# Reordering the final pair's FFN and the tail unit: steps interleaved into the last edge chunks on the tensor engine, and the scalar engine's step order at the end

A Trainium2 kernel in raw Bass, reviewed for correctness before it was run.

## The reference

~~~python
import numpy as np
import jax
import jax.numpy as jnp
def _softmax(x, axis=-1):
    return jax.nn.softmax(x, axis=axis)
def _gelu(x):
    return jax.nn.gelu(x, approximate=True)
def _silu(x):
    return jax.nn.silu(x)
def _sigmoid(x):
    return jax.nn.sigmoid(x)
def _layernorm(x, axis=-1, eps=1e-05):
    m = jnp.mean(x, axis=axis, keepdims=True)
    v = jnp.var(x, axis=axis, keepdims=True)
    return (x - m) / jnp.sqrt(v + eps)
def _scatter_add(tgt, idx, src, axis=0):
    return tgt.at[idx].add(src)
def _segment_sum(src, seg, n):
    return jax.ops.segment_sum(src, seg, n)
kernel_name = 'mk_gnn_ffn_d1_gnn_r32_29fac0'
def setup_inputs(seed: int=0):
    np.random.seed(seed)
    _w = jnp.asarray
    def _rec_inputs():
        import jax
        import jax.numpy as jnp
        _gk = jax.random.key(seed)
        x = -0.0002117 + 1 * jax.random.normal(jax.random.fold_in(_gk, 1), (3125, 256), jnp.float32)
        src = jax.random.randint(jax.random.fold_in(_gk, 2), (50000,), 0, 3125, jnp.int32)
        dst = jax.random.randint(jax.random.fold_in(_gk, 3), (50000,), 0, 3125, jnp.int32)
        _o = jnp.argsort(dst, stable=True)
        src = src[_o]
        dst = dst[_o]
        edge_weight = jax.random.uniform(jax.random.fold_in(_gk, 12), (50000,), jnp.float32, 0.0, 1)
        return (x, src, dst, edge_weight)
    x, src, dst, edge_weight = _rec_inputs()
    def _L0_gnn_setup():
        import jax, jax.numpy as jnp
        import numpy as np
        N_NODES = 3125
        N_EDGES = 100000
        IN_FEATS = 256
        OUT_FEATS = 256
        key = jax.random.key(seed)
        k1, k2, k3, k4, k5, k6 = jax.random.split(key, 6)
        features = jax.random.normal(k1, (N_NODES, IN_FEATS), dtype=jnp.float32)
        edge_src = jax.random.randint(k2, (N_EDGES,), 0, N_NODES, dtype=jnp.int64)
        edge_dst = jnp.sort(jax.random.randint(k3, (N_EDGES,), 0, N_NODES, dtype=jnp.int64))
        edge_weight = jax.random.uniform(k4, (N_EDGES,), dtype=jnp.float32)
        bound = 1.0 / np.sqrt(IN_FEATS)
        W = jax.random.uniform(k5, (OUT_FEATS, IN_FEATS), dtype=jnp.float32, minval=-bound, maxval=bound)
        b = jax.random.uniform(k6, (OUT_FEATS,), dtype=jnp.float32, minval=-bound, maxval=bound)
        return {'features': features, 'edge_src': edge_src, 'edge_dst': edge_dst, 'edge_weight': edge_weight, 'W': W, 'b': b}
    _L0_gnn_all = _L0_gnn_setup()
    _L0_gnn_in = {k: v for k, v in _L0_gnn_all.items() if k in ('W', 'b')}
    del _L0_gnn_all
    def _L0_ffn_setup():
        import jax, jax.numpy as jnp
        import numpy as np
        B, A = (128, 8)
        IN, OUT = (256, 256)
        SH1, SH2 = (256, 128)
        EH1, EH2 = (128, 64)
        E, TOPK = (4, 2)
        def _shared_mlp(x, W1, b1, W2, b2, W3, b3):
            h = jax.nn.relu(x @ W1 + b1)
            h = jax.nn.relu(h @ W2 + b2)
            return h @ W3 + b3
        def _experts_mlp(x, eW1, eb1, eW2, eb2, eW3, eb3):
            h = jax.nn.relu(jnp.einsum('baf,efh->ebah', x, eW1) + eb1[:, None, None, :])
            h = jax.nn.relu(jnp.einsum('ebah,ehg->ebag', h, eW2) + eb2[:, None, None, :])
            o = jnp.einsum('ebag,ego->ebao', h, eW3) + eb3[:, None, None, :]
            return jnp.moveaxis(o, 0, -1)
        key = jax.random.key(seed)
        ks = jax.random.split(key, 16)
        s = 0.05
        return {'x': jax.random.normal(ks[0], (B, A, IN), jnp.float32), 'sW1': jax.random.normal(ks[1], (IN, SH1), jnp.float32) * s, 'sb1': jnp.zeros((SH1,), jnp.float32), 'sW2': jax.random.normal(ks[2], (SH1, SH2), jnp.float32) * s, 'sb2': jnp.zeros((SH2,), jnp.float32), 'sW3': jax.random.normal(ks[3], (SH2, OUT), jnp.float32) * s, 'sb3': jnp.zeros((OUT,), jnp.float32), 'eW1': jax.random.normal(ks[4], (E, IN, EH1), jnp.float32) * s, 'eb1': jnp.zeros((E, EH1), jnp.float32), 'eW2': jax.random.normal(ks[5], (E, EH1, EH2), jnp.float32) * s, 'eb2': jnp.zeros((E, EH2), jnp.float32), 'eW3': jax.random.normal(ks[6], (E, EH2, OUT), jnp.float32) * s, 'eb3': jnp.zeros((E, OUT), jnp.float32), 'gW': jax.random.normal(ks[7], (IN, E), jnp.float32) * s, 'gb': jnp.zeros((E,), jnp.float32)}
    _L0_ffn_all = _L0_ffn_setup()
    _L0_ffn_in = {k: v for k, v in _L0_ffn_all.items() if k in ('sW1', 'sb1', 'sW2', 'sb2', 'sW3', 'sb3', 'eW1', 'eb1', 'eW2', 'eb2', 'eW3', 'eb3', 'gW', 'gb')}
    del _L0_ffn_all
    return {'x': x, 'src': src, 'dst': dst, 'edge_weight': edge_weight, 'L0_gnn_W': _L0_gnn_in['W'], 'L0_gnn_b': _L0_gnn_in['b'], 'L0_ffn_sW1': _L0_ffn_in['sW1'], 'L0_ffn_sb1': _L0_ffn_in['sb1'], 'L0_ffn_sW2': _L0_ffn_in['sW2'], 'L0_ffn_sb2': _L0_ffn_in['sb2'], 'L0_ffn_sW3': _L0_ffn_in['sW3'], 'L0_ffn_sb3': _L0_ffn_in['sb3'], 'L0_ffn_eW1': _L0_ffn_in['eW1'], 'L0_ffn_eb1': _L0_ffn_in['eb1'], 'L0_ffn_eW2': _L0_ffn_in['eW2'], 'L0_ffn_eb2': _L0_ffn_in['eb2'], 'L0_ffn_eW3': _L0_ffn_in['eW3'], 'L0_ffn_eb3': _L0_ffn_in['eb3'], 'L0_ffn_gW': _L0_ffn_in['gW'], 'L0_ffn_gb': _L0_ffn_in['gb']}
def reference(x, src, dst, edge_weight, L0_gnn_W, L0_gnn_b, L0_ffn_sW1, L0_ffn_sb1, L0_ffn_sW2, L0_ffn_sb2, L0_ffn_sW3, L0_ffn_sb3, L0_ffn_eW1, L0_ffn_eb1, L0_ffn_eW2, L0_ffn_eb2, L0_ffn_eW3, L0_ffn_eb3, L0_ffn_gW, L0_ffn_gb):
    import jax
    import jax.numpy as jnp
    def _L0_gnn_ref(features, edge_src, edge_dst, edge_weight, W, b):
        import jax, jax.numpy as jnp
        import numpy as np
        N_NODES = 3125
        N_EDGES = 100000
        IN_FEATS = 256
        OUT_FEATS = 256
        msgs = features[edge_src] * edge_weight[:, None]
        agg = jax.ops.segment_sum(msgs, edge_dst, num_segments=N_NODES, indices_are_sorted=True)
        return jnp.einsum('ni,oi->no', agg, W) + b
    def _L0_ffn_ref(x, sW1, sb1, sW2, sb2, sW3, sb3, eW1, eb1, eW2, eb2, eW3, eb3, gW, gb):
        import jax, jax.numpy as jnp
        import numpy as np
        B, A = (128, 8)
        IN, OUT = (256, 256)
        SH1, SH2 = (256, 128)
        EH1, EH2 = (128, 64)
        E, TOPK = (4, 2)
        def _shared_mlp(x, W1, b1, W2, b2, W3, b3):
            h = jax.nn.relu(x @ W1 + b1)
            h = jax.nn.relu(h @ W2 + b2)
            return h @ W3 + b3
        def _experts_mlp(x, eW1, eb1, eW2, eb2, eW3, eb3):
            h = jax.nn.relu(jnp.einsum('baf,efh->ebah', x, eW1) + eb1[:, None, None, :])
            h = jax.nn.relu(jnp.einsum('ebah,ehg->ebag', h, eW2) + eb2[:, None, None, :])
            o = jnp.einsum('ebag,ego->ebao', h, eW3) + eb3[:, None, None, :]
            return jnp.moveaxis(o, 0, -1)
        all_out = _experts_mlp(x, eW1, eb1, eW2, eb2, eW3, eb3)
        shared = _shared_mlp(x, sW1, sb1, sW2, sb2, sW3, sb3)
        gates = jax.nn.softmax(x @ gW + gb, axis=-1)
        topv, topi = jax.lax.top_k(gates, TOPK)
        topw = jax.nn.softmax(topv, axis=-1)
        sel = jnp.take_along_axis(all_out, topi[:, :, None, :], axis=-1)
        gated = jnp.sum(sel * topw[:, :, None, :], axis=-1)
        return shared + gated
    x = x + _L0_gnn_ref(_layernorm(x, axis=-1), src, dst, edge_weight, L0_gnn_W, L0_gnn_b)
    x = x + _L0_ffn_ref(_layernorm(x, axis=-1)[None], L0_ffn_sW1, L0_ffn_sb1, L0_ffn_sW2, L0_ffn_sb2, L0_ffn_sW3, L0_ffn_sb3, L0_ffn_eW1, L0_ffn_eb1, L0_ffn_eW2, L0_ffn_eb2, L0_ffn_eW3, L0_ffn_eb3, L0_ffn_gW, L0_ffn_gb)[0]
    return x
_drawn_inputs = setup_inputs
def setup_inputs(seed=0):
    import zlib
    import numpy as np
    out = dict(_drawn_inputs(seed))
    spreads = {'L0_ffn_sb1': (0.0, 0.671),
     'L0_ffn_sb2': (0.0, 0.318),
     'L0_ffn_sb3': (0.0, 0.1),
     'L0_ffn_eb1': (0.0, 0.8),
     'L0_ffn_eb2': (0.0, 0.794),
     'L0_ffn_eb3': (0.0, 0.1),
     'L0_ffn_gb': (0.0, 0.615)}
    factors = {}
    for name, (base, spread) in spreads.items():
        noise = np.random.default_rng([zlib.crc32(name.encode()), seed]).standard_normal(out[name].shape)
        drawn = base * np.exp(spread * noise) if base else spread * noise
        out[name] = jnp.asarray(drawn.astype(out[name].dtype))
    for name, factor in factors.items():
        out[name] = (out[name] * factor).astype(out[name].dtype)
    return out
~~~

## The kernel before

This version passed the check below.

Parts that the change does not touch are left out, as marked.

~~~python
from contextlib import ExitStack
import concourse.bass as bass
from concourse import mybir
P = 128
F32 = mybir.dt.float32
BF16 = mybir.dt.bfloat16
I32 = mybir.dt.int32
ALU = mybir.AluOpType
ACT = mybir.ActivationFunctionType
AX_X = mybir.AxisListType.X
LN_EPS = 1e-5
N_NODES, N_EDGES, D = 3125, 50000, 256
KD = D // P
N_TILES = -(-N_NODES // P)
TAIL = N_NODES - (N_TILES - 1) * P
PAIR = 2 * P
N_PAIRS = N_NODES // PAIR
N_CHUNKS = -(-N_EDGES // P)
TAIL_EDGES = N_EDGES - (N_CHUNKS - 1) * P
STEP = 8
BATCH = 8
PER_PAIR = PAIR // STEP
BATCHES = PER_PAIR // BATCH
COLS = -(-N_CHUNKS // BATCH) * BATCH
MARGIN = 44
WINDOW = STEP + 2 * MARGIN
LAST_CHUNKS = N_CHUNKS - N_PAIRS * PER_PAIR
LONE, END = N_PAIRS - 1, N_PAIRS
LOW = -(-MARGIN // STEP)
CARRY = STEP * LOW + MARGIN
SUMS = PAIR + CARRY
END_CHUNK = -(-(P + MARGIN) // STEP)
E = 4
H1 = 6
GEN = 4
# ... lines 36 to 40 left out
def build(nc, x, ends, ends_tail, wgt, wgt_tail, gnn_wt, gnn_b, sw1, ew1, b1,
          sw2, ew2, b2, sw3, ew3, b3, gate_w, gate_b, out, force_general=False):
    table = nc.dram_tensor("normalised_rows", [N_NODES, D], F32)
    with ExitStack() as ctx:
        def sb(name, shape, dt=F32):
            return ctx.enter_context(nc.sbuf_tensor(name, shape, dt))
        def bank(name):
            return ctx.enter_context(nc.psum_tensor(name, [P, 512], F32))
        def sem(name):
            return ctx.enter_context(nc.semaphore(name))
# ... lines 51 to 131 left out
        agg_ps = [ctx.enter_context(nc.psum_tensor(f"agg{k}_ps", [P, KD, 512], F32)) for k in range(2)]
# ... lines 133 to 141 left out
        LG = 0
        MT = P
# ... lines 144 to 192 left out
        ROWS_AFTER = 3
        N_LOADS = 16
# ... lines 195 to 254 left out
        @block.gpsimd
        def _(pool):
            pool.iota(starts[:, :], pattern=[[STEP, COLS]], base=-MARGIN, channel_multiplier=0,
                      allow_small_or_imprecise_dtypes=True).then_inc(s_const, 1)
            pool.iota(iota[:, :], pattern=[[1, P]], base=0, channel_multiplier=0,
                      allow_small_or_imprecise_dtypes=True).then_inc(s_const, 1)
            pool.memset(ident[:, :], 0.0).then_inc(s_const, 1)
            pool.memset(before[:, :, :], 1.0).then_inc(s_const, 1)
            pool.memset(owner[:, :, :], 1.0).then_inc(s_const, 1)
            pool.wait_ge(s_const, 5)
            pool.affine_select(out=ident[:, :], in_=ident[:, :], compare_op=ALU.not_equal, fill=1.0,
                               base=0, pattern=[[-1, P]], channel_multiplier=1).then_inc(s_const, 1)
            pool.affine_select(out=before[:, :, :], in_=before[:, :, :], compare_op=ALU.is_gt,
                               fill=0.0, base=0, pattern=[[1, E], [-1, E]],
                               channel_multiplier=0).then_inc(s_const, 1)
            pool.affine_select(out=owner[:, :, :], in_=owner[:, :, :], compare_op=ALU.is_ge,
                               fill=0.0, base=0, pattern=[[P, 2], [1, P]],
                               channel_multiplier=-64).then_inc(s_const, 1)
            pool.wait_ge(s_const, 8)
            pool.affine_select(out=owner[:, :, :], in_=owner[:, :, :], compare_op=ALU.is_ge,
                               fill=0.0, base=63, pattern=[[-P, 2], [-1, P]],
                               channel_multiplier=64).then_inc(s_const, 1)
            pool.wait_ge(s_src, 1)
            for j in range(PER_PAIR):
                pool.indirect_dma_start(
                    rows[:, j, :], None, x[:, :],
                    bass.IndirectOffsetOnAxis(ap=src_now[:, 0, j:j + 1], axis=0)
                ).then_inc(s_rows[j], 16)
            pool.wait_ge(s_table, 16 * len(groups))
            pool.wait_ge(s_flag, 1)
            def gather_pair(i, parity, chunks=PER_PAIR):
                pool.wait_ge(s_staged, i + 1)
                pool.sem_inc(s_held["pool"], 1)
                for j in range(chunks):
                    if j % BATCH == 0:
                        pool.wait_ge(s_used[j // BATCH], i)
                        pool.sem_inc(s_held["pool"], 1)
                    pool.indirect_dma_start(
                        rows[:, j, :], None, table[:, :],
                        bass.IndirectOffsetOnAxis(ap=src_now[:, parity, j:j + 1], axis=0)
                    ).then_inc(s_rows[j], 16)
            with pool.If(pool.value_load(flag[0:1, 0:1], min_val=0, max_val=1)):
                pool.wait_ge(s_row_normed, 1)
                with pool.Fori(0, COLS // GEN) as g:
                    pool.wait_ge(s_gen_idx, g + 1)
                    pool.sem_inc(s_held["pool"], 1)
                    for j in range(GEN):
                        pool.indirect_dma_start(
                            rows[:, j, :], None, table[:, :],
                            bass.IndirectOffsetOnAxis(ap=src_now[:, 1, j:j + 1], axis=0)
                        ).then_inc(s_gen_rows[j], 16)
            with pool.Else():
                gather_pair(1, 1)
                with pool.Fori(2, N_PAIRS, 2) as i:
                    gather_pair(i, 0)
                    gather_pair(i + 1, 1)
                gather_pair(N_PAIRS, 0, LAST_CHUNKS)
        @block.scalar
        def _(act):
            act.wait_ge(s_pad, 2)
            act.dma_start(ends_all[0:TAIL_EDGES, N_CHUNKS - 1:N_CHUNKS, :],
                          ends_tail).then_inc(s_edges, 16)
            act.dma_start(w_all[0:TAIL_EDGES, N_CHUNKS - 1:N_CHUNKS], wgt_tail).then_inc(s_edges, 16)
            act.wait_ge(s_pad, 7)
            def normalise_rows(b):
                c = slice(b * BATCH, (b + 1) * BATCH)
                act.wait_ge(s_row_var, b + 1)
                act.activation(row_std[:, c], row_mv[:, c, 1], ACT.Sqrt,
                               bias=eps[:, :]).then_inc(s_row_std, 1)
                act.wait_ge(s_row_shift, b + 1)
                for j in range(b * BATCH, (b + 1) * BATCH):
                    last = act.activation(rows[:, j, :], rows[:, j, :], ACT.Identity,
                                          bias=row_shift[:, j:j + 1], scale=row_rstd[:, j:j + 1])
                last.then_inc(s_row_normed, 1)
            for g, (t0, n) in enumerate(groups):
                r = P if n == 4 else TAIL
                act.wait_ge(s_var0, g + 1)
                act.activation(std0[0:r, t0:t0 + n], mv0[0:r, t0:t0 + n, 1], ACT.Sqrt,
                               bias=eps[0:r, :]).then_inc(s_std0, 1)
                act.wait_ge(s_shift0, g + 1)
                for t in range(t0, t0 + min(n, 3)):
                    last = act.activation(xn_all[0:r, t, :], x_sb[0:r, t, :], ACT.Identity,
                                          bias=shift0[0:r, t:t + 1], scale=rstd0[0:r, t:t + 1])
                last.then_inc(s_normed, 1)
                if g == ROWS_AFTER - 1:
                    normalise_rows(0)
            def copy_sums(q, parity):
                act.wait_ge(s_summed, q + 1)
                if not (isinstance(q, int) and q == 0):
                    act.wait_ge(s["lin"], q)
                n = PAIR if isinstance(q, int) and q == END else SUMS
                act.activation(sums[parity][:, :, 0:n], agg_ps[parity][:, :, 0:n],
                               ACT.Copy).then_inc(s_copied, 1)
            def ffn_steps(q):
                _, T, tok, u = unit(q)
                used = set_is_used(q)
                n = q + 1
                def deviation():
                    act.wait_ge(s["var"], n)
                    act.activation(u.std[:, 0:T], u.mv[:, 0:T, 1], ACT.Sqrt,
                                   bias=eps[:, :]).then_inc(s["std"], 1)
                def copy_turned():
                    act.wait_ge(s["turned"], n)
                    if used:
                        act.wait_ge(s_l1[2], q)
                    act.activation(u.xt[:, :, 0:tok], by_half(u.mid_ps)[:, :, 0:tok],
                                   ACT.Copy).then_inc(s["xt"], 1)
                def gates_exp():
                    act.wait_ge(s["low"], n)
                    act.activation(u.ex[:, 0:T, :], u.low[:, 0:T, :], ACT.Exp).then_inc(s["ex"], 1)
                def weights_exp():
                    act.wait_ge(s["glow"], n)
                    act.activation(u.gex[:, 0:T, :], u.glow[:, 0:T, :], ACT.Exp).then_inc(s["gex"], 1)
                def relu1(k):
                    if k == 0 and used:
                        act.wait_ge(s["l2"], q)
                    act.wait_ge(s_l1[k], n)
                    for m in (2 * k, 2 * k + 1):
                        last = act.activation(u.h1[:, m, 0:tok],
                                              by_half(u.hid_ps[k % 2])[:, m % 2, 0:tok],
                                              ACT.Relu, bias=b1_sb[:, m:m + 1])
                    last.then_inc(s[("h1a", "h1b", "h1")[k]], 1)
                def relu2():
                    act.wait_ge(s["l2"], n)
                    if used:
                        act.wait_ge(s["end"], q)
                    act.activation(u.h2[:, 0, 0:tok], u.hid_ps[1][:, 0:tok], ACT.Relu,
                                   bias=b2_sb[:, 0:1])
                    for k in range(2):
                        last = act.activation(u.h2[:, 1 + k, 0:tok],
                                              by_half(u.hid_ps[0])[:, k, 0:tok],
                                              ACT.Relu, bias=b2_sb[:, 1 + k:2 + k])
                    last.then_inc(s["h2"], 1)
                return (deviation, copy_turned, gates_exp, lambda: relu1(0), weights_exp,
                        lambda: relu1(1), lambda: relu1(2), relu2)
            def ffn(q):
                for step in ffn_steps(q):
                    step()
            act.wait_ge(s_flag, 1)
            with act.If(act.value_load(flag[0:1, 0:1], min_val=0, max_val=1)):
                ffn(0)
                with act.Fori(1, LONE) as q:
                    ffn(q)
                ffn(LONE)
                ffn(END)
            with act.Else():
                for b in range(1, BATCHES):
                    normalise_rows(b)
                copy_sums(0, 0)
                ffn(0)
                with act.Fori(1, LONE - 1, 2) as q:
                    copy_sums(q, 1)
                    ffn(q)
                    copy_sums(q + 1, 0)
                    ffn(q + 1)
                copy_sums(LONE, 1)
                std_a, xt_a, ex_a, h1a_a, gex_a, h1b_a, h1_a, h2_a = ffn_steps(LONE)
                std_b, xt_b, ex_b, h1a_b, gex_b, h1b_b, h1_b, h2_b = ffn_steps(END)
                for step in (std_a,
                             lambda: copy_sums(END, 0),
                             xt_a,
                             std_b,
                             h1a_a,
                             ex_a,
                             h1b_a,
                             gex_a,
                             h1_a,
                             xt_b,
                             h2_a,
                             ex_b,
                             h1a_b,
                             gex_b,
                             h1b_b,
                             h1_b,
                             h2_b):
                    step()
        @block.tensor
        def _(pe):
            pe.wait_ge(s_const, 9)
            pe.wait_ge(s_away, 1)
            pe.transpose(sets[0].mid_ps[0:1, 0:P], away_max[:, :], ident[:, :]).then_inc(s_away_t, 1)
            pe.wait_ge(s_flag, 1)
            pe.wait_ge(s_pad, 7)
            def clear(parity):
                for k in range(KD):
                    pe.matmul(agg_ps[parity][:, k, 0:SUMS], zero_l[:, :], zero_r[:, 0:SUMS],
                              start=True, stop=False, skip_group_check=True)
            def add_chunk(j, parity, first_node):
                skip = max(-first_node, 0)
                for k in range(KD):
                    last = pe.matmul(agg_ps[parity][:, k, first_node + skip:first_node + WINDOW],
                                     rows[:, j, k * P:(k + 1) * P], select[:, j, skip:],
                                     start=False, stop=False, skip_group_check=True)
                return last
            def ffn(q, ready, sums_q):
                tile, T, tok, u = unit(q)
                used = set_is_used(q)
                n = q + 1
                rows_of = [min(tok - t * P, P) for t in range(T)]
                def linear():
                    if isinstance(q, int) and q == 0:
                        pe.wait_ge(s_w, 16 * N_LOADS)
                    pe.wait_ge(ready[0], ready[1])
                    if used:
                        pe.wait_ge(s["y"], q)
                    for t in range(T):
                        for k in range(KD):
                            last = pe.matmul(u.tok_ps[:, t * D:(t + 1) * D],
                                             sums_q[:, k, t * P:(t + 1) * P],
                                             gnn_wt_sb[:, k, :], start=(k == 0), stop=(k == KD - 1))
                    last.then_inc(s["lin"], 1)
                def turn():
                    pe.wait_ge(s["xn"], n)
                    if used:
                        pe.wait_ge(s["mixt"], q)
                    for t in range(T):
                        for k in range(KD):
                            last = pe.transpose(u.mid_ps[:, k * PAIR + t * P:k * PAIR + (t + 1) * P],
                                                u.xn[:, t, k * P:(k + 1) * P], ident[:, :])
                    last.then_inc(s["turned"], 1)
                def logits():
                    pe.wait_ge(s["xt"], n)
                    for t in range(T):
                        for k in range(KD):
                            last = pe.matmul(u.mid_ps[0:rows_of[t], LG + t * E:LG + (t + 1) * E],
                                             u.xt[:, k, t * P:t * P + rows_of[t]], gate_w_sb[:, k, :],
                                             start=(k == 0), stop=(k == KD - 1))
                    last.then_inc(s["logits"], 1)
                def layer1(b):
                    if b == 2:
                        pe.wait_ge(s["h1a"], n)
                    elif used:
                        pe.wait_ge(s["h2"], q)
                    for m in (2 * b, 2 * b + 1):
                        for k in range(KD):
                            w = sw1_sb[:, k, m * P:(m + 1) * P] if m < 2 else ew1_sb[:, k, m - 2, :]
                            last = pe.matmul(by_half(u.hid_ps[b % 2])[:, m % 2, 0:tok], w, u.xt[:, k, 0:tok],
                                             start=(k == 0), stop=(k == KD - 1))
                    last.then_inc(s_l1[b], 1)
                def layer2():
                    pe.wait_ge(s["h1"], n)
                    for k in range(KD):
                        pe.matmul(u.hid_ps[1][:, 0:tok], sw2_sb[:, k, :], u.h1[:, k, 0:tok],
                                  start=(k == 0), stop=(k == KD - 1))
                    for e in range(E):
                        last = pe.matmul(by_half(u.hid_ps[0])[:, e // 2, 0:tok], ew2_sb[:, e, :],
                                         u.h1[:, 2 + e, 0:tok], start=(e % 2 == 0), stop=(e % 2 == 1))
                    last.then_inc(s["l2"], 1)
                def turn_gates():
                    pe.wait_ge(s["mix"], n)
                    for t in range(T):
                        last = pe.transpose(u.mid_ps[0:E + 1, MT + t * P:MT + (t + 1) * P],
                                            u.mix[:, t, :], ident[:, :])
                    last.then_inc(s["mix_turned"], 1)
                def spread():
                    pe.wait_ge(s["mixt"], n)
                    pe.wait_ge(s["x1"], n)
                    for k in range(2):
                        last = pe.matmul(by_half(u.tok_ps)[:, k, 0:tok], owner[:, k, :],
                                         u.mix_t[:, 0:tok], start=True, stop=True)
                    last.then_inc(s["spread"], 1)
                def layer3():
                    pe.wait_ge(s["mixed"], n)
                    for t in range(T):
                        o = u.tok_ps[0:rows_of[t], t * D:(t + 1) * D]
                        c = slice(t * P, t * P + rows_of[t])
                        pe.matmul(o, u.h2[:, 0, c], sw3_sb[:, :], start=True, stop=False)
                        for k in range(2):
                            pe.matmul(o, u.h2[:, 1 + k, c], ew3_sb[:, k, :], start=False, stop=False)
                        last = pe.matmul(o, u.mix_t[:, c], b3_sb[:, :], start=False, stop=True)
                    last.then_inc(s["end"], 1)
                return (linear, turn, logits, lambda: layer1(0), lambda: layer1(1),
                        lambda: layer1(2), turn_gates, layer2, spread, layer3)
            def pair(i, parity):
                first = isinstance(i, int) and i == 0
                last_pair = isinstance(i, int) and i == LONE
                steps = {}
                if not first:
                    alone = isinstance(i, int) and i == 1
                    lin, trn, lgt, l1a, l1b, l1c, tgt, l2, spr, l3 = ffn(
                        i - 1, (s_copied, 1) if alone else (s_combined, i - 1), sums[1 - parity])
                    steps = {10: [lin], 15: [trn], 18: [lgt, l1a], 19: [l1b], 20: [l1c],
                             23: [l2], 26: [tgt], 28: [spr], 31: [l3]}
                    if last_pair:
                        steps = {8: [lin], 13: [trn], 16: [lgt, l1a], 17: [l1b], 18: [l1c],
                                 22: [tgt, l2], 24: [spr], 28: [l3]}
                for j in range(PER_PAIR):
                    if j % BATCH == 0:
                        pe.wait_ge(s_select[j // BATCH], i + 1)
                    if not first:
                        pe.wait_ge(s_rows[j], 16 * (i + 1))
                    elif j % BATCH == 0:
                        pe.wait_ge(s_row_normed, j // BATCH + 1)
                    begin = STEP * j - MARGIN
                    if not first and j < LOW:
                        last = add_chunk(j, 1 - parity, begin + PAIR)
                    elif last_pair and j >= END_CHUNK:
                        last = add_chunk(j, 1 - parity, begin - P)
                    else:
                        last = add_chunk(j, parity, begin)
                    if j % BATCH == BATCH - 1:
                        last.then_inc(s_used[j // BATCH], 1)
                    elif j == LOW - 1 and not first or j == END_CHUNK - 1 and last_pair:
                        last.then_inc(s_summed, 1)
                    if j == 2 * BATCH:
                        if not first:
                            pe.wait_ge(s_copied, i)
                        clear(1 - parity)
                    for step in steps.get(j, []):
                        step()
            def last_chunks(steps):
                pe.wait_ge(s_select[0], END + 1)
                for j in range(LAST_CHUNKS):
                    for step in steps.get(j, []):
                        step()
                    pe.wait_ge(s_rows[j], 16 * (END + 1))
                    last = add_chunk(j, 0, STEP * j - MARGIN + P)
                last.then_inc(s_summed, 1)
            with pe.If(pe.value_load(flag[0:1, 0:1], min_val=0, max_val=1)):
                with pe.Fori(0, COLS // GEN) as g:
                    for j in range(GEN):
                        pe.wait_ge(s_gen_rows[j], 16 * (g + 1))
                    pe.sem_inc(s_held["pe"], 1)
                    with pe.Fori(0, N_TILES) as t:
                        step = g * N_TILES + t + 1
                        pe.wait_ge(s_gen_sel, step)
                        for k in range(KD):
                            for j in range(GEN):
                                last = pe.matmul(agg_ps[0][:, k, 0:P],
                                                 rows[:, j, k * P:(k + 1) * P],
                                                 gen_select[:, j, :],
                                                 start=(j == 0), stop=(j == GEN - 1))
                        last.then_inc(s_gen_sum, 1)
                def run(q):
                    for step in ffn(q, (s_combined, q + 1), sums[0]):
                        step()
                run(0)
                with pe.Fori(1, LONE) as q:
                    run(q)
                run(LONE)
                run(END)
            with pe.Else():
                clear(0)
                pair(0, 0)
                pair(1, 1)
                with pe.Fori(2, LONE - 1, 2) as i:
                    pair(i, 0)
                    pair(i + 1, 1)
                pair(LONE - 1, 0)
                pair(LONE, 1)
                lin_a, trn_a, lgt_a, l1a_a, l1b_a, l1c_a, tgt_a, l2_a, spr_a, l3_a = ffn(
                    LONE, (s_combined, LONE), sums[1])
                lin_b, trn_b, lgt_b, l1a_b, l1b_b, l1c_b, tgt_b, l2_b, spr_b, l3_b = ffn(
                    END, (s_combined, END), sums[0])
                last_chunks({1: [lin_a], 6: [trn_a]})
                for step in (lin_b,
                             lgt_a,
                             l1a_a,
                             l1b_a,
                             l1c_a,
                             trn_b,
                             l2_a,
                             lgt_b,
                             l1a_b,
                             tgt_a,
                             l1b_b,
                             spr_a,
                             l1c_b,
                             tgt_b,
                             l2_b,
                             spr_b,
                             l3_a,
                             l3_b):
                    step()
        @block.vector
        def _(dve):
            dve.memset(x_sb[:, N_TILES - 1, :], 0.0).then_inc(s_x_pad, 1)
            dve.memset(ends_all[:, N_CHUNKS - 1:COLS, :], N_NODES - 1).then_inc(s_pad, 1)
            dve.memset(w_all[:, N_CHUNKS - 1:COLS], 0.0).then_inc(s_pad, 1)
            dve.memset(ew2_sb[:, :, :], 0.0).then_inc(s_pad, 1)
            dve.memset(zero_l[:, :], 0.0).then_inc(s_pad, 1)
            dve.memset(zero_r[:, :], 0.0).then_inc(s_pad, 1)
            for u in sets:
                last = dve.memset(u.mix[:, :, :], 1.0)
            last.then_inc(s_pad, 1)
            dve.memset(eps[:, :], LN_EPS).then_inc(s_pad, 1)
            def stage(i, parity, n=PER_PAIR):
                if not (isinstance(i, int) and i < 2):
                    dve.wait_ge(s_used[BATCHES - 1], i - 1)
                c = bass.ds(i * PER_PAIR, n)
                if not (isinstance(i, int) and i == 0):
                    dve.tensor_copy(src_now[:, parity, 0:n], src_all[:, c])
                dve.tensor_copy(rel_now[:, parity, 0:n], rel_all[:, c])
                dve.tensor_copy(w_now[:, parity, 0:n], w_all[:, c]).then_inc(s_staged, 1)
            def selectors(i, b, parity):
                if b == 0:
                    dve.wait_ge(s_staged, i + 1)
                if not (isinstance(i, int) and i == 0):
                    dve.wait_ge(s_used[b], i)
                for j in range(b * BATCH, (b + 1) * BATCH):
                    last = dve.tensor_scalar(select[:, j, :], iota[:, 0:WINDOW],
                                             rel_now[:, parity, j:j + 1], w_now[:, parity, j:j + 1],
                                             ALU.is_equal, ALU.mult)
                last.then_inc(s_select[b], 1)
            dve.wait_ge(s_ends, 16)
            dve.tensor_copy(src_now[:, 0, :], src_all[:, 0:PER_PAIR]).then_inc(s_src, 1)
            def statistics(g):
                t0, n = groups[g]
                r = P if n == 4 else TAIL
                dve.wait_ge(s_x[g], 16)
                for t in range(t0, t0 + n):
                    last = dve.bn_stats(stats0[0:r, t, :], x_sb[0:r, t, :])
                last.then_inc(s_stats0, 1)
                dve.wait_ge(s_stats0, g + 1)
                for t in range(t0, t0 + n):
                    last = dve.bn_aggr(mv0[0:r, t, :], stats0[0:r, t, :])
                last.then_inc(s_var0, 1)
            def reciprocals(g):
                t0, n = groups[g]
                r = P if n == 4 else TAIL
                dve.wait_ge(s_std0, g + 1)
                dve.reciprocal(rstd0[0:r, t0:t0 + n], std0[0:r, t0:t0 + n]).then_inc(s_rstd0, 1)
                dve.wait_ge(s_rstd0, g + 1)
                dve.scalar_tensor_tensor(out=shift0[0:r, t0:t0 + n], in0=mv0[0:r, t0:t0 + n, 0],
                                         scalar=-1.0, in1=rstd0[0:r, t0:t0 + n],
                                         op0=ALU.mult, op1=ALU.mult).then_inc(s_shift0, 1)
                if n == 4:
                    t = t0 + 3
                    dve.tensor_scalar(xn_all[:, t, :], x_sb[:, t, :], mv0[:, t, 0:1],
                                      rstd0[:, t:t + 1], ALU.subtract,
                                      ALU.mult).then_inc(s_normed_v, 1)
            def edge_tables():
                dve.wait_ge(s_edges, 16 * 3)
                dve.wait_ge(s_const, 9)
                dve.tensor_copy(dst_f[:, :], dst_i).then_inc(s_edge, 1)
                dve.wait_ge(s_edge, 1)
                dve.tensor_tensor(rel_all[:, :], dst_f[:, :], starts[:, :], ALU.subtract).then_inc(s_edge, 1)
                dve.wait_ge(s_edge, 2)
                dve.tensor_scalar(away[:, :], rel_all[:, :], (WINDOW - 1) / 2, None,
                                  ALU.subtract).then_inc(s_edge, 1)
                dve.wait_ge(s_edge, 3)
                dve.tensor_reduce(away_max[:, :], away[:, :], AX_X, ALU.max,
                                  apply_absolute_value=True).then_inc(s_away, 1)
            def choose_path():
                dve.wait_ge(s_away_t, 1)
                dve.tensor_reduce(farthest[:, :], sets[0].mid_ps[0:1, 0:P], AX_X, ALU.max).then_inc(s_away, 1)
                dve.wait_ge(s_away, 2)
                dve.tensor_scalar(flag[:, :], farthest[:, :], -1.0 if force_general else WINDOW / 2, None,
                                  ALU.is_gt).then_inc(s_flag, 1)
            def row_statistics(b):
                c = slice(b * BATCH, (b + 1) * BATCH)
                for j in range(b * BATCH, (b + 1) * BATCH):
                    dve.wait_ge(s_rows[j], 16)
                    last = dve.bn_stats(row_stats[:, j, :], rows[:, j, :])
                last.then_inc(s_row_stats, 1)
                dve.wait_ge(s_row_stats, b + 1)
                for j in range(b * BATCH, (b + 1) * BATCH):
                    last = dve.bn_aggr(row_mv[:, j, :], row_stats[:, j, :])
                last.then_inc(s_row_var, 1)
                dve.wait_ge(s_row_std, b + 1)
                dve.reciprocal(row_rstd[:, c], row_std[:, c]).then_inc(s_row_rstd, 1)
                dve.wait_ge(s_row_rstd, b + 1)
                dve.scalar_tensor_tensor(out=row_shift[:, c], in0=row_mv[:, c, 0], scalar=-1.0,
                                         in1=row_rstd[:, c], op0=ALU.mult,
                                         op1=ALU.mult).then_inc(s_row_shift, 1)
            edge_tables()
            statistics(0)
            for g in range(1, len(groups)):
                statistics(g)
                reciprocals(g - 1)
                if g == ROWS_AFTER:
                    row_statistics(0)
                    choose_path()
                    stage(0, 0)
                    selectors(0, 0, 0)
            reciprocals(len(groups) - 1)
            dve.wait_ge(s_flag, 1)
            def add_bias(q):
                if isinstance(q, int) and q == 0:
                    dve.wait_ge(s_w, 16 * N_LOADS)
                    dve.wait_ge(s_normed, len(groups))
                tile, T, _, _ = unit(q)
                xq = x_sb[:, bass.ds(tile, T), :]
                dve.tensor_tensor(xq, xq, gnn_b_sb[:, :].unsqueeze(1).to_broadcast([P, T, D]),
                                  ALU.add).then_inc(s_resid, 1)
            def ffn(q):
                tile, T, tok, u = unit(q)
                used = set_is_used(q)
                n = q + 1
                def residual():
                    dve.wait_ge(s_resid, n)
                    dve.wait_ge(s["lin"], n)
                    if used:
                        dve.wait_ge(s["y"], q)
                    dve.tensor_tensor(u.x1[:, 0:T, :], by_half(u.tok_ps)[:, 0:T, :],
                                      x_sb[:, bass.ds(tile, T), :], ALU.add).then_inc(s["x1"], 1)
                    dve.wait_ge(s["x1"], n)
                    for t in range(T):
                        last = dve.bn_stats(u.stats[:, t, :], u.x1[:, t, :])
                    last.then_inc(s["stats"], 1)
                    dve.wait_ge(s["stats"], n)
                    dve.sem_inc(s_held["dve"], 1)
                    for t in range(T):
                        last = dve.bn_aggr(u.mv[:, t, :], u.stats[:, t, :])
                    last.then_inc(s["var"], 1)
                    dve.wait_ge(s["std"], n)
                    dve.reciprocal(u.rstd[:, 0:T], u.std[:, 0:T]).then_inc(s["rstd"], 1)
                    dve.wait_ge(s["rstd"], n)
                    if used:
                        dve.wait_ge(s["turned"], q)
                    for t in range(T):
                        last = dve.tensor_scalar(u.xn[:, t, :], u.x1[:, t, :], u.mv[:, t, 0:1],
                                                 u.rstd[:, t:t + 1], ALU.subtract, ALU.mult)
                    last.then_inc(s["xn"], 1)
                def route():
                    R = slice(0, P), slice(0, T)
                    each = [P, T, E]
                    two = [P, T, E, E]
                    def wide(v):
                        return v[R].unsqueeze(2).to_broadcast(each)
# ... lines 775 to 933 left out
def kernel(x, src, dst, edge_weight, L0_gnn_W, L0_gnn_b, L0_ffn_sW1, L0_ffn_sb1, L0_ffn_sW2,
# ... lines 935 to 958 left out
    for name, a in zip(names, laid):
        a = np.ascontiguousarray(a)
        arrays[f"in_{name}"] = a
        args.append(nc.dram_tensor(f"in_{name}", a.shape, mybir.dt.from_np(a.dtype),
                                   kind="ExternalInput").ap())
    out = nc.dram_tensor("out", (N_NODES, D), F32, kind="ExternalOutput").ap()
# ... lines 965 to 967 left out
~~~

## The change

The tail of the fast path should keep the tensor engine busy while the last seven edge chunks are gathered. The last full pair's linear step and transposes start earlier among those chunks, and its gate logits and first layer-1 block are brought in before the seventh chunk. On the scalar engine the second softmax exponential of that pair is placed after the tail unit's transposed copy, so that the ReLUs and the copy feeding the tensor engine come first.

~~~diff
--- before.py
+++ after.py
@@ -416,11 +416,11 @@
                              std_b,
                              h1a_a,
                              ex_a,
                              h1b_a,
-                             gex_a,
                              h1_a,
                              xt_b,
+                             gex_a,
                              h2_a,
                              ex_b,
                              h1a_b,
                              gex_b,
@@ -605,9 +605,9 @@
                 lin_a, trn_a, lgt_a, l1a_a, l1b_a, l1c_a, tgt_a, l2_a, spr_a, l3_a = ffn(
                     LONE, (s_combined, LONE), sums[1])
                 lin_b, trn_b, lgt_b, l1a_b, l1b_b, l1c_b, tgt_b, l2_b, spr_b, l3_b = ffn(
                     END, (s_combined, END), sums[0])
-                last_chunks({1: [lin_a], 6: [trn_a]})
+                last_chunks({0: [lin_a], 4: [trn_a], 6: [lgt_a, l1a_a]})
                 for step in (lin_b,
                              lgt_a,
                              l1a_a,
                              l1b_a,
~~~

## The check

The check is the build for the chip, then a run in the instruction-level simulator with its race detector on. The run must end, and the outputs must be finite and agree with the reference within bounds. The ways it can end:

A. it passes
B. a data race: two accesses to the same memory (SBUF, PSUM or DRAM) that nothing orders, a PSUM bank conflict among them
C. a semaphore race: a wait that different increments can meet, or an increment or clear that is not ordered with a wait and can change what the wait sees
D. deadlock or hang: instructions wait on each other for ever, whether the build finds the cycle, the simulator stops, or the run times out
E. NaN or inf turns up in an output or on the way
F. wrong values: finite, but they differ from the reference by more than the check allows
G. a read of memory that was never written or still holds another tile's data, or an access out of bounds
H. the build refuses the kernel: no space, an operand or instruction that the hardware rules do not allow, or a check of the builder such as low-precision accumulation
I. the chip stops the program with an error

## The review, before the run

**Which path runs.** Destinations are sorted and uniform. Each chunk covers about 8 nodes, and the largest standard deviation of a sorted position is about 7 nodes. With `MARGIN = 44` the flag stays 0 and the `Else` branches run. The edit touches only these branches.

**Sizes.** `N_CHUNKS` = 391, `N_PAIRS` = 12 and `PER_PAIR` = 32, so `LAST_CHUNKS` = 7, `LONE` = 11 and `END` = 12. `last_chunks` runs j = 0..6, so key 6 of the new dictionary is used. Its steps are issued before `add_chunk(6, ...)`.

**`s_summed` against `s["xt"]`, the place that deserves the least trust.**
- `LOW` = 6 and `END_CHUNK` = 22. Pairs 1..11 each raise `s_summed` once at j = 5, and the last pair raises it again at j = 21. Neither j is 7 modulo 8, so the earlier `s_used` arm does not swallow them. That gives 12.
- The 13th increment is `last.then_inc(s_summed, 1)` after the loop in `last_chunks`, on the matmul of chunk 6.
- At j = 6 the PE now first runs `lgt_a`, which does `pe.wait_ge(s["xt"], n)` with n = 12.
- `ffn(0)` and the loop over q = 1..10 raise `s["xt"]` to 11. The 12th comes only from `xt_a` on ACT.
- ACT's order is `std_a`, `copy_sums(END, 0)`, `xt_a`. `copy_sums(END, 0)` executes `act.wait_ge(s_summed, q + 1)`, which is 13.

The PE therefore waits for `xt_a` before issuing chunk 6. ACT waits for chunk 6 before issuing `xt_a`. The Trainium skill's architecture page says each engine has its own instruction stream and that engines synchronize only through semaphores. ACT executes in order, so nothing lets `xt_a` pass the blocked wait. No other shown instruction raises either semaphore, and the cycle does not depend on timing.

In the old order the last chunks contained only `lin_a` and `trn_a`. `trn_a` needs `xn`, which needs `std_a`, and that stands before `copy_sums(END, 0)`. `lgt_a` came after the 13th increment, so the old version was free of this cycle.

**Steps issued twice.** The list after `last_chunks` still begins `lin_b, lgt_a, l1a_a`, so both moved steps would run again.
- `s["logits"]` and `s_l1[0]` would reach 13 before the tail unit's own steps. The END waits for 13 could then be met by LONE's repeat.
- The second `l1a_a` would rewrite `hid_ps[0]` while `relu1(0)` may be reading it. `pe.wait_ge(s["h2"], q)` is already satisfied and orders nothing new.
- These are real race faults, but they lie behind the blocked wait and are never reached.

**`lin_a` at j = 0 and `trn_a` at j = 4.** Their own waits (`s_combined`, `s["y"]`, `s["xn"]`, `s["mixt"]`) guard the reads and writes. The old version already needed `xn` before chunk 6, and nothing shown ties it to chunks 4 and 5. `copy_sums(END, 0)` also waits `s["lin"]` >= 12, which `lin_a` meets at j = 0.

**`gex_a` after `xt_b`.** `xt_b` needs `trn_b`, which needs the DVE's `xn` for END. Whether the DVE reaches that before waiting for LONE's `gex` is in lines not shown. A second cycle is possible there, but ACT stops earlier.

**Found safe.**
- Row gathers: `pe.wait_ge(s_rows[j], 16 * (END + 1))` matches 13 gathers per used slot.
- Selectors: `s_select[0]` >= 13 is unchanged.
- Shapes, dtypes, PSUM allocation and operand rules are untouched.
- Numerics are unchanged, since the arithmetic is the same.

Chances: A 1%, B 2%, C 2%, D 93%, E 0.5%, F 0.5%, G 0.5%, H 0.3%, I 0.2%.

Forecast: D

## The result

The version deadlocked.

~~~text
DeadlockException: Deadlock detected!
simulate(): machine quiescent with 41 timeline(s) still parked — deadlock:
  core 0 I-120: parked on SemWait { wait: SyncWait { sync_type: semaphore, id: 198, ant_name: Some("ffn_y"), wait_mode: sem_ge_imm, wait_value: Some(12), wait_reg: None }, receive_overhead_ns: 0 }
  core 0 I-2148: parked on DeviceAcquire { device: Engine { engine: PE, component: WAIT_STAGE }, role: OTHER, parts: DeviceParts { mask: 65535, mode: 0 } }
  core 0 I-2148: parked on SemWait { wait: SyncWait { sync_type: semaphore, id: 185, ant_name: Some("ffn_xt"), wait_mode: sem_ge_imm, wait_value: Some(12), wait_reg: None }, receive_overhead_ns: 29 }
  core 0 I-2149: parked on DeviceAcquire { device: Engine { engine: PE, component: WAIT_STAGE }, role: OTHER, parts: DeviceParts { mask: 65535, mode: 0 } }
  core 0 I-2151: parked on DeviceAcquire { device: Engine { engine: PE, component: WAIT_STAGE }, role: OTHER, parts: DeviceParts { mask: 65535, mode: 0 } }
  core 0 I-2152: parked on DeviceAcquire { device: Engine { engine: PE, component: WAIT_STAGE }, role: OTHER, parts: DeviceParts { mask: 65535, mode: 0 } }
  core 0 I-2153: parked on DeviceAcquire { device: Engine { engine: PE, component: WAIT_STAGE }, role: OTHER, parts: DeviceParts { mask: 65535, mode: 0 } }
  core 0 I-2154: parked on DeviceAcquire { device: Engine { engine: PE, component: WAIT_STAGE }, role: OTHER, parts: DeviceParts { mask: 65535, mode: 0 } }
  core 0 I-2156: parked on DeviceAcquire { device: Engine { engine: PE, component: WAIT_STAGE }, role: OTHER, parts: DeviceParts { mask: 65535, mode: 0 } }
  core 0 I-2157: parked on DeviceAcquire { device: Engine { engine: PE, component: WAIT_STAGE }, role: OTHER, parts: DeviceParts { mask: 65535, mode: 0 } }
  core 0 I-2159: parked on DeviceAcquire { device: Engine { engine: PE, component: ISSUE_QUEUE }, role: OTHER, parts: DeviceParts { mask: 65535, mode: 0 } }
  core 0 I-3474: parked on SemWait { wait: SyncWait { sync_type: semaphore, id: 175, ant_name: Some("s_copied"), wait_mode: sem_ge_imm, wait_value: Some(13), wait_reg: None }, receive_overhead_ns: 7 }
  core 0 I-3476: parked on DeviceAcquire { device: Engine { engine: DVE, component: WAIT_STAGE }, role: OTHER, parts: DeviceParts { mask: 65535, mode: 0 } }
  core 0 I-3586: parked on SemWait { wait: SyncWait { sync_type: semaphore, id: 96, ant_name: Some("barrier_Pool_Activation_PE_DVE_SP_gather"), wait_mode: sem_ge_imm, wait_value: Some(4), wait_reg: None }, receive_overhead_ns: 8 }
[cut]
~~~

## The repair

A later version passed the same check. Against the failing version:

~~~diff
--- before.py
+++ after.py
@@ -530,20 +530,19 @@
                 last_pair = isinstance(i, int) and i == LONE
                 steps = {}
                 if not first:
                     alone = isinstance(i, int) and i == 1
                     lin, trn, lgt, l1a, l1b, l1c, tgt, l2, spr, l3 = ffn(
                         i - 1, (s_copied, 1) if alone else (s_combined, i - 1), sums[1 - parity])
                     steps = {10: [lin], 15: [trn], 18: [lgt, l1a], 19: [l1b], 20: [l1c],
                              23: [l2], 26: [tgt], 28: [spr], 31: [l3]}
                     if last_pair:
-                        steps = {8: [lin], 13: [trn], 16: [lgt, l1a], 17: [l1b], 18: [l1c],
-                                 22: [tgt, l2], 24: [spr], 28: [l3]}
+                        steps = {8: [lin], 12: [trn], 15: [lgt, l1a], 16: [l1b], 17: [l1c], 21: [tgt, l2], 23: [spr], 27: [l3]}
                 for j in range(PER_PAIR):
                     if j % BATCH == 0:
                         pe.wait_ge(s_select[j // BATCH], i + 1)
                     if not first:
                         pe.wait_ge(s_rows[j], 16 * (i + 1))
                     elif j % BATCH == 0:
                         pe.wait_ge(s_row_normed, j // BATCH + 1)
                     begin = STEP * j - MARGIN
                     if not first and j < LOW:
@@ -600,19 +599,19 @@
                 with pe.Fori(2, LONE - 1, 2) as i:
                     pair(i, 0)
                     pair(i + 1, 1)
                 pair(LONE - 1, 0)
                 pair(LONE, 1)
                 lin_a, trn_a, lgt_a, l1a_a, l1b_a, l1c_a, tgt_a, l2_a, spr_a, l3_a = ffn(
                     LONE, (s_combined, LONE), sums[1])
                 lin_b, trn_b, lgt_b, l1a_b, l1b_b, l1c_b, tgt_b, l2_b, spr_b, l3_b = ffn(
                     END, (s_combined, END), sums[0])
-                last_chunks({0: [lin_a], 4: [trn_a], 6: [lgt_a, l1a_a]})
+                last_chunks({0: [lin_a], 6: [trn_a]})
                 for step in (lin_b,
                              lgt_a,
                              l1a_a,
                              l1b_a,
                              l1c_a,
                              trn_b,
                              l2_a,
                              lgt_b,
                              l1a_b,
~~~

## Which parts matter

Each of these was run through the same check:

- only the part of the repair at lines 539 to 540 (from `steps = {8: [lin], 13: [trn], 16: [lgt, l1a], 17: [l1b], 18: [l1c],`) of the failing version: deadlocked, as before
- only the part of the repair at lines 609 to 609 (from `last_chunks({0: [lin_a], 4: [trn_a], 6: [lgt_a, l1a_a]})`) of the failing version: passed the check

## Why

**The lines.** The fault is key 6 of the new dictionary:

`last_chunks({0: [lin_a], 4: [trn_a], 6: [lgt_a, l1a_a]})`

`last_chunks` runs `for step in steps.get(j, []):` before `add_chunk` for the same j. `LAST_CHUNKS` is 391 - 12 × 32 = 7, so j ends at 6. The moved steps therefore stand in front of chunk 6, the last chunk, and its matmul carries the closing `last.then_inc(s_summed, 1)`.

**Code order on the tensor engine.**
1. At j = 6 `lgt_a` comes first and executes `pe.wait_ge(s["xt"], n)` with n = `LONE` + 1 = 12.
2. `add_chunk(6, ...)` follows, and then the increment of `s_summed`.

**Code order on the scalar engine.**
1. `copy_sums(END, 0)` comes first and executes `act.wait_ge(s_summed, q + 1)`, which is 13.
2. `xt_a` follows, whose copy makes the 12th increment of `s["xt"]`.

**The counts.**
- `s_summed` gets one increment at j = 5 in each of pairs 1 to 11, and one more at j = 21 in the last pair. That is 12. Only the increment after chunk 6 makes 13.
- `s["xt"]` gets 11 increments from `ffn(0)` and the trips for q = 1 to 10. Only `xt_a` makes 12.

The tensor engine's wait for 12 stands before the increment that the scalar engine needs. The scalar engine's wait for 13 stands before the increment that the tensor engine needs. Neither can move.

**The message.**
- I-2148 is parked on `ffn_xt` at 12, and later PE instructions are parked behind it in WAIT_STAGE and ISSUE_QUEUE. This must be the first `lgt_a`: the repeat after `last_chunks` waits for the same value and could not block once the first had passed.
- I-3474 waits for `s_copied` at 13, which only `copy_sums(END, 0)` supplies. It is a victim. A DVE instruction is queued close behind it, but its own source line is left out.
- `ffn_y` at 12 and the barrier are likewise still waiting. The lines that issue them appear to be among those left out.
- The scalar engine's park on `s_summed` is not in the printed part, which is cut. It follows from the code and fits the missing `s_copied`.

**The repair.** The run with only the `last_chunks` line changed passed, so that line removes the fault. It takes `lgt_a` and `l1a_a` out from in front of chunk 6. `s_summed` can then reach 13 before the tensor engine waits for `xt`. This is a cure: the circular wait is gone, and the outputs agree with the reference.

The same edit also ends the double issue of `lgt_a` and `l1a_a`, which still stand in the list after `last_chunks`. What that repeat would have done by itself was not run.

The edit also moves `trn_a` from key 4 to key 6. No run separates the two moves. In the failing run, however, the tensor engine had got past `trn_a` to reach `lgt_a`, so `trn_a` at 4 did not block. Deleting key 6 alone should be the smallest repair (not run).

The changed step table of the last pair (`steps = {8: [lin], 12: [trn], ...`) has nothing to do with the fault: applied alone, it deadlocked as before. The move of `gex_a` after `xt_b` is also innocent, because the passing version keeps it.

**Not settled.** The runs do not show whether the duplicated steps would have given a race or wrong values. They also do not show whether `lgt_a` could run safely after chunk 6 inside `last_chunks` with the repeats removed.

## On a chip

The kernel would hang on a chip as well, since the two waits form a cycle whatever the timing. This rests on the code and on the Trainium skill's page on debugging hangs, which names an unsatisfiable set of semaphore waits as a cause of kernel hangs; no chip run is shown.

## The review in hindsight

The review was right. The deciding step was to place both waits against both increments in code order: "The PE therefore waits for `xt_a` before issuing chunk 6. ACT waits for chunk 6 before issuing `xt_a`." It got there by noticing that a step keyed at j is issued before that j's `add_chunk`, and by counting `s_summed` to 12 and `s["xt"]` to 11. The message names the same wait, `ffn_xt` at 12.

Two side remarks went beyond what the message shows. It left open "A second cycle is possible there" for `gex_a` after `xt_b`; the passing version keeps that order, so there is none. The needed DVE lines are left out, so the code shown could not have closed this. It also called the repeated `lgt_a` and `l1a_a` "real race faults", which no run shows. The code supports it, since no shown wait orders the second `l1a_a` after `relu1(0)` of the same unit, and the review rightly placed it behind the blocked wait.

## What to carry to other kernels

When a step is moved earlier in one engine's stream, list every increment it has jumped in front of. For each, ask whether the producer of the moved step's wait must first consume that increment, on its own engine or through a chain of other engines. Count both semaphores to the exact value at the last trip, because a cycle can be present in the tail and absent from every earlier trip. When steps are moved from one list to another, also check that they have left the old list.
